# A change to a kernel

A Trainium2 kernel in Tile. Each change is traced through the code before it is run; then its result is given, and at the end why.

## The inputs

From the reference program:

~~~python
kernel_name = 'mk_adaln_attn_ffn_d1_seqx_r4_553b1d'
~~~

The reference program's inputs, by name, type and shape:

~~~text
x: float32 [8, 512, 256]
cond_1024: float32 [8, 256]
L0_cond_Wx: float32 [256, 256]
L0_cond_Wh: float32 [256, 256]
L0_cond_b: float32 [256]
L0_attn_A_log: float32 [64]
L0_attn_D: float32 [256]
L0_attn_C_re: float32 [256, 64]
L0_attn_C_im: float32 [256, 64]
L0_attn_log_dt: float32 [256]
L0_cond2_W_f: float32 [256, 256]
L0_cond2_b_f: float32 [256]
L0_cond2_W_i: float32 [256, 256]
L0_cond2_b_i: float32 [256]
L0_cond2_W_h: float32 [256, 256]
L0_cond2_b_h: float32 [256]
L0_ffn_router_w: float32 [256, 16]
L0_ffn_router_b: float32 [16]
L0_ffn_w_gate: float32 [16, 256, 352]
L0_ffn_w_up: float32 [16, 256, 352]
L0_ffn_w_down: float32 [16, 352, 256]
L0_ffn_sw_gate: float32 [256, 352]
L0_ffn_sw_up: float32 [256, 352]
L0_ffn_sw_down: float32 [352, 256]
~~~

## The kernel

This version passes the check below. Parts that the changes do not touch are left out, as marked.

~~~python
import numpy as np
from contextlib import ExitStack
import concourse.bass as bass
import concourse.tile as tile
from concourse import mybir
from concourse.masks import make_identity
F32 = mybir.dt.float32
F32R = mybir.dt.float32r
F16 = mybir.dt.float16
I32 = mybir.dt.int32
U32 = mybir.dt.uint32
AF = mybir.ActivationFunctionType
ALU = mybir.AluOpType
AX = mybir.AxisListType
PSUM = bass.MemoryType.PSUM
DRAM = bass.MemoryType.DRAM
B, T, D = 8, 512, 256
C, L, W, NCHEAP = 16, 32, 40, 20
NS = 64
CL = 64
GP = 16
NG = 128 // GP
E, F, CAP = 16, 352, 640
CARRY_TOL = 2e-6
WARM = 16
def body(tc, A, out, dbg=None):
    nc = tc.nc
    dbg = dbg or {}
    with ExitStack() as es:
        const = es.enter_context(tc.tile_pool(name="const", bufs=1))
        dram = es.enter_context(tc.tile_pool(name="dram", bufs=1, space=DRAM))
        ident = const.tile([128, 128], F32, name="ident")
        make_identity(nc, ident)
        idh = const.tile([128, 128], F16, name="idh")
        nc.vector.tensor_copy(idh, ident)
        h0T = const.tile([128, 2, B], F32, name="h0T")
        slab = es.enter_context(tc.tile_pool(name="slab", bufs=1))
# ... lines 38 to 41 left out
        if "x1" in dbg:
            nc.sync.dma_start(dbg["x1"].rearrange("(k p) b t -> p k b t", p=128), x1)
            return
        stage_ffn(tc, A, es, ident, h0T, x1, slab, dram, out, dbg)
def carry_differs(nc, pool, pt, ident, s0, end):
    df = pool.tile([128, 2, 120], F32, tag="df", name="df", bufs=1)
    nc.vector.tensor_tensor(df, s0[:, :, 8:128], end[:, :, 0:120], ALU.subtract)
    mx = pool.tile([128, 1], F32, tag="mx", name="mx", bufs=1)
    nc.vector.tensor_reduce(mx, df.rearrange("p k n -> p (k n)"), AX.X, ALU.max, apply_absolute_value=True)
    p = pt.tile([128, 512], F32, tag="pt", name="p")
    nc.tensor.transpose(p[0:1, 0:128], mx, ident)
    m1 = pool.tile([1, 1], F32, tag="m1", name="m1", bufs=1)
    nc.vector.tensor_reduce(m1, p[0:1, 0:128], AX.X, ALU.max)
    flag = pool.tile([1, 1], I32, tag="flag", name="flag", bufs=1)
    nc.vector.tensor_scalar(flag, m1, CARRY_TOL, None, ALU.is_gt)
    return flag
def stage_rnn_conv(tc, A, es, ident, idh, h0T, slab, dram, dbg):
    nc = tc.nc
    xp = es.enter_context(tc.tile_pool(name="xp", bufs=1))
    x32 = xp.tile([128, 2, L, 128], F32, name="x32")
    tabs = es.enter_context(tc.tile_pool(name="tabs", bufs=1))
    tw = es.enter_context(tc.tile_pool(name="tw", bufs=1))
    cst = es.enter_context(tc.tile_pool(name="cst", bufs=1))
    pt = es.enter_context(tc.tile_pool(name="pt", bufs=1, space=PSUM))
    NB = 3
    tab = [tabs.tile([128, 6, 2, GP * NS], F16, name=f"tab{i}") for i in range(NB)]
    xw = slab.tile([128, L, 2, 2, 128], F16, tag="A", name="xw")
    H = slab.tile([128, 2, T, 2, B], F16, tag="B", name="H")
    NA = W - L
    order = list(range(L - NA, L)) + list(range(0, L - NA))
    S = 256.0
    with ExitStack() as r:
        wk = r.enter_context(tc.tile_pool(name="wk", bufs=2))
        wp = r.enter_context(tc.tile_pool(name="wp", bufs=1))
        pr = r.enter_context(tc.tile_pool(name="pr", bufs=2, space=PSUM))
        pw = r.enter_context(tc.tile_pool(name="pw", bufs=3, space=PSUM))
# ... lines 78 to 82 left out
        wz = tw.tile([128, 256], F16, tag="t2", name="wz")
        nc.vector.memset(wz, 0.0)
        pz = pt.tile([128, 512], F32, tag="pt", name="pz")
        for _ in range(WARM):
            nc.tensor.matmul(pz[:, 0:256], wz[:, 0:128], wz, start=True, stop=True)
        def weight(nm, q, tag):
            w = tw.tile([128, 2, 256], F32, tag=tag, name="w")
            q.dma_start(w, A[nm].rearrange("(k p) n -> p k n", p=128))
            hi = wp.tile([128, 2, 256], F16, name="hi" + nm)
            lo = wp.tile([128, 2, 256], F16, name="lo" + nm)
            nc.vector.tensor_scalar(hi, w, S, None, ALU.mult)
            nc.vector.scalar_tensor_tensor(lo, w, S, hi, ALU.mult, ALU.subtract)
            return hi, lo
        wxh, wxl = weight("L0_cond_Wx", nc.scalar, "t1")
        bias = wp.tile([128, 2], F32, name="bias")
# ... lines 98 to 100 left out
        s0 = wp.tile([128, 2, 128], F32, name="s0")
        end = wp.tile([128, 2, 128], F32, name="end")
        def xprep():
            for g in range(L // 4):
                t0 = order[g * 4]
                xh = wk.tile([128, 2, 512], F16, tag="xh", name="xh")
                xl = wk.tile([128, 2, 512], F16, tag="xl", name="xl")
                for k in range(2):
                    xf = x32[:, k, t0:t0 + 4, :].rearrange("p t n -> p (t n)")
                    nc.vector.tensor_copy(xh[:, k, :], xf)
                    nc.vector.tensor_tensor(xl[:, k, :], xf, xh[:, k, :], ALU.subtract)
                yield
                for m in range(2):
                    p = pw.tile([128, 512], F32, tag="pw", name="pw")
                    seq = [(w, x, k) for (w, x) in ((wxh, xh), (wxl, xh), (wxh, xl)) for k in range(2)]
                    for n, (w, x, k) in enumerate(seq):
                        nc.tensor.matmul(p, w[:, k, m * 128:(m + 1) * 128], x[:, k, :], start=(n == 0), stop=(n == 5))
                    pv = p.rearrange("p (t n) -> p t n", t=4)
                    hi, lo = xw[:, t0:t0 + 4, 0, m, :], xw[:, t0:t0 + 4, 1, m, :]
                    nc.scalar.activation(hi, pv, AF.Identity, bias=bias[:, m:m + 1])
                    nc.vector.scalar_tensor_tensor(lo, pv, bias[:, m:m + 1], hi, ALU.add, ALU.subtract)
                    yield
        def state(full):
            st = []
            for z in range(2):
                hs = wk.tile([128, 2, 2, 64], F16, tag=f"hs{z}", name="hs")
                st.append((hs[:, 0], hs[:, 1], wk.tile([128, 2, 64], F32, tag=f"hf{z}", name="hf", bufs=1) if full else None))
            return st
        def state_H(t):
            st = []
            for z in range(2):
                hl = []
                for q in range(2):
                    o = H[:, q, L - 1 - t, :, :]
                    hl.append(bass.AP(tensor=o.tensor, offset=o.offset + (C - 1 - z * 8) * L * 16,
                                      ap=[list(o.ap[0]), [8, 2], [-16 * L, 8], [1, 8]]))
                st.append((hl[0], hl[1], wk.tile([128, 2, 64], F32, tag=f"hf{z}", name="hf", bufs=1)))
            return st
        pmm = InOrder(tc, nc.tensor.matmul)
        def lanes(v, lo):
            return v[:, :, lo:64] if len(v.shape) == 3 else v
        def step(tau, coff, hin, cheap, dst, keep=None):
            for z in range(2):
                lo, n = max(coff - z * 64, 0), 64 - max(coff - z * 64, 0)
                x0 = z * 64 + lo - coff
                ps = pr.tile([128, 2, 64], F32, tag=f"pr{z}", name="ps")
                seq = [(m, idh, xw[:, tau, q, m, x0:x0 + n]) for q in range(1 if cheap else 2) for m in range(2)]
                if hin is not None:
                    for w, q in [(whh, 0)] if cheap else [(whh, 0), (whl, 0), (whh, 1)]:
                        seq += [(m, w[:, k, m * 128:(m + 1) * 128], lanes(hin[z][q], lo)[:, k]) for k in range(2) for m in range(2)]
                for c, (m, w, v) in enumerate(seq):
                    pmm(ps[:, m, lo:64], w, v, start=(c == 0), stop=(c >= len(seq) - 2), skip_group_check=True)
                hi, low, hf = dst[z]
                like = lambda v: v.rearrange("p k (c b) -> p k c b", b=B) if len(hi.shape) == 4 else v
                nc.scalar.activation(lanes(hi, lo), like(ps[:, :, lo:64]), AF.Tanh, scale=1 / S)
                if hf is not None:
                    hv = keep[:, :, z * 64 + lo:z * 64 + 64] if keep is not None else hf[:, :, lo:64]
                    nc.scalar.activation(hv, ps[:, :, lo:64], AF.Tanh, scale=1 / S)
                    nc.vector.tensor_tensor(lanes(low, lo), like(hv), lanes(hi, lo), ALU.subtract)
        def main_phase(side=None):
            st = state(False)
            for z in range(2):
                src = s0[:, :, z * 64:(z + 1) * 64]
                nc.vector.tensor_copy(st[z][0], src)
                nc.vector.tensor_tensor(st[z][1], src, st[z][0], ALU.subtract)
            for t in range(L):
                nx = state_H(t)
                step(t, 0, st, False, nx, end if t == L - 1 else None)
                st = nx
                if side is not None:
                    side(t)
        prep = xprep()
        for _ in range(3):
            next(prep)
        tables = None
        steps = [(L - NA + w, 16) for w in range(NA)] + [(w, 8) for w in range(L)]
        st = None
        for n, (tau, coff) in enumerate(steps):
            next(prep, None)
            if n == 0:
                whh, whl = weight("L0_cond_Wh", nc.scalar, "t2")
            if n == 4:
                tables = s4d_tables(tc, A, cst, pt, ident, tab, dram)
                table_values, place = tables[0:2]
            if n > 4 and n % 10 == 5 and n // 10 < NB:
                hl = table_values(n // 10, tw, True)
                if n > 10:
                    nc.gpsimd.memset(tab[n // 10].rearrange("p a h n -> p (a h n)").bitcast(F32), 0.0)
                place(n // 10, hl, tab[n // 10])
            nx = state(n + 1 >= NCHEAP)
            if n == NA - 1:
                nc.vector.tensor_copy(nx[0][0][:, :, 8:16], h0T)
            step(tau, coff, st, n < NCHEAP, nx, s0 if n == len(steps) - 1 else None)
            st = nx
        nc.vector.tensor_copy(s0[:, :, 0:8], h0T)
        table_values, place, dec, mask = tables
        hl3 = []
        main_phase(lambda t: hl3.append(table_values(3, tw, True)) if t == 2 else None)
        flag = carry_differs(nc, wk, pt, ident, s0, end)
        fv = nc.values_load(flag[0:1, 0:1], min_val=0, max_val=1)
        with tc.If(fv > 0):
# ... lines 202 to 204 left out
    if "u" in dbg:
        uo = dbg["u"]
        for hl in range(2):
            for k in range(2):
                nc.sync.dma_start(uo[hl, k * 128:(k + 1) * 128], H[:, hl, :, k])
        return None
    U = slab.tile([128, 128, 2, 64], F16, tag="A", name="U")
    with ExitStack() as r:
        pu = r.enter_context(tc.tile_pool(name="pu", bufs=4, space=PSUM))
        n = 0
        for b in range(B):
            for hl in range(2):
                pp = pu.tile([128, 8, 128], F16, tag="pu", name="pp")
# ... lines 218 to 221 left out
                if n % 2 == 0:
                    nc.scalar.copy(U[:, :, hl, b * 8:(b + 1) * 8], src)
                else:
                    nc.vector.tensor_copy(U[:, :, hl, b * 8:(b + 1) * 8], src)
                n += 1
    Y = U.rearrange("p q l n -> p q (l n)").bitcast(F32)
    with ExitStack() as r:
        pg = r.enter_context(tc.tile_pool(name="pg", bufs=2, space=PSUM))
        py = r.enter_context(tc.tile_pool(name="py", bufs=2, space=PSUM))
        cw = r.enter_context(tc.tile_pool(name="cw", bufs=2))
        tw2 = r.enter_context(tc.tile_pool(name="tw2", bufs=1))
        t3 = slab.tile([128, 6, 2, GP * NS], F16, tag="B", name="t3")
        tab = tab + [t3]
        NB += 1
        fl = lambda t: t.rearrange("p q b c -> p (q b c)")
        nc.vector.memset(t3[:, 0:3], 0.0)
        nc.gpsimd.memset(t3[:, 3:6], 0.0)
        place(3, hl3[0], t3)
        vals = {4: table_values(4, tw2, False), 5: table_values(5, tw, False)}
        for g in range(NG * 2):
# ... lines 242 to 245 left out
            G = pg.tile([128, 8, 64], F32, tag="pg", name="G")
            Yp = py.tile([128, 8, 8, 8], F32, tag="py", name="Yp")
# ... lines 248 to 250 left out
            dm = cw.tile([128, 8, 8, 8], F32, tag="dm", name="dm")
            nc.gpsimd.tensor_tensor(dm, dec[:, g * 8:g * 8 + 8].unsqueeze(2).unsqueeze(3).broadcast_to([128, 8, 8, 8]),
                                    mask.unsqueeze(1).unsqueeze(1).broadcast_to([128, 8, 8, 8]), ALU.mult)
            S_ = cw.tile([128, 8, 8, 8], F32, tag="S", name="S")
            nc.vector.tensor_tensor_scan(fl(S_), fl(dm), G.rearrange("p q n -> p (q n)"), 0.0, ALU.mult, ALU.add)
            R = cw.tile([128, 2, 8, 8, 7], F16, tag="R", name="R")
            Sv = S_.rearrange("p q b c -> p (q b) c")[:, :, 0:7]
            Rv = R.rearrange("p l q b c -> p l (q b) c")
            nc.scalar.copy(Rv[:, 0], Sv)
            nc.vector.tensor_tensor(Rv[:, 1], Sv, Rv[:, 0], ALU.subtract)
            for q in range(8):
                yv = Yp[:, q].rearrange("p b c -> p (b c)")
                for n, (a, l) in enumerate(((0, 0), (1, 0), (0, 1))):
                    nc.tensor.matmul(yv, tv[:, a, q], U[:, g * 8 + q, l, :], start=(q == 0 and n == 0), stop=False, skip_group_check=True)
            for q in range(8):
                for n, (a, l) in enumerate(((0, 0), (1, 0), (0, 1))):
                    nc.tensor.matmul(Yp[:, q, :, 1:8], qv[:, a, q], R[:, l, q], start=False, stop=(n == 2), skip_group_check=True)
            nc.scalar.copy(Y[:, g * 8:(g + 1) * 8, :], Yp.rearrange("p q b c -> p q (b c)"))
            if z == 1 and gg + NB < NG:
                place(gg + NB, vals.pop(gg + NB), tb)
                if gg + NB + 2 < NG:
                    vals[gg + NB + 2] = table_values(gg + NB + 2, tw if gg % 2 else tw2, False)
        x1 = slab.tile([128, 2, B, T], F32, tag="B", name="x1")
        px = r.enter_context(tc.tile_pool(name="px", bufs=3, space=PSUM))
        xv = x32.rearrange("p k t (c r b) -> p k b c r t", r=2, b=B)
        for b in range(B):
            for c4 in range(2):
                p = px.tile([128, 4, 2, 64], F32, tag="px", name="p")
                for j in range(4):
                    nc.tensor.transpose(p[:, j].rearrange("p h t -> p (h t)"), Y[:, :, b * 8 + c4 * 4 + j], ident)
                for k in range(2):
                    nc.vector.tensor_tensor(
                        x1[:, k, b, c4 * 256:(c4 + 1) * 256].rearrange("p (c r t) -> p c r t", c=4, r=2),
                        p[:, :, k, :].rearrange("p c (r t) -> p c r t", r=2),
                        xv[:, k, b, c4 * 4:c4 * 4 + 4], ALU.add)
    return x1
def s4d_tables(tc, A, cst, pt, ident, tab, dram):
    nc = tc.nc
    dtp = cst.tile([128, 128], F32, name="dtp")
    dtrow = cst.tile([128, 128], F32, name="dtrow")
    arow = cst.tile([128, NS], F32, name="arow")
    acol = cst.tile([128, 1], F32, name="acol")
    ct = cst.tile([128, 128], F32, name="ct")
    dcol = cst.tile([128, 2], F32, name="dcol")
# ... lines 295 to 306 left out
    dec = cst.tile([128, 128], F32, name="dec")
    nc.scalar.activation(dec, dta, AF.Exp, scale=-float(CL))
    tcol = cst.tile([128, NS], F32, name="tcol")
    nc.gpsimd.iota(tcol, [[1, NS]], base=1, channel_multiplier=0, allow_small_or_imprecise_dtypes=True)
    ri = cst.tile([128, 1], I32, name="ri")
    nc.gpsimd.iota(ri, [[0, 1]], base=0, channel_multiplier=1)
    nc.vector.tensor_scalar(ri, ri, 1, None, ALU.arith_shift_right)
    scol = cst.tile([128, 1], F32, name="scol")
    nc.vector.tensor_copy(scol, ri)
    nc.vector.tensor_scalar(scol, scol, -1.0, None, ALU.mult)
    ones2 = cst.tile([128, 2], F16, name="ones2")
# ... lines 318 to 320 left out
    mask = cst.tile([128, 8], F32, name="mask")
    nc.vector.memset(mask, 1.0)
    nc.vector.memset(mask[:, 0:1], 0.0)
    clear = lambda t: t.rearrange("p a h n -> p (a h n)").bitcast(F32)
    nc.gpsimd.memset(clear(tab[0]), 0.0)
    k0 = cst.tile([128, 2], F32, name="k0")
    one2 = cst.tile([128, 2], F32, name="one2")
    nc.vector.tensor_copy(one2, ones2)
    p = pt.tile([128, 512], F32, tag="pt", name="p")
    nc.tensor.matmul(p[:, 0:2], ct, one2, start=True, stop=True)
    nc.vector.tensor_tensor(k0, p[:, 0:2], dcol, ALU.add)
    k0hl = cst.tile([128, 2, 2], F16, name="k0hl")
    nc.vector.tensor_copy(k0hl[:, 0, :], k0)
    nc.vector.tensor_tensor(k0hl[:, 1, :], k0, k0hl[:, 0, :], ALU.subtract)
    KR = 2 * CL + 1
    kd = dram.tile([NG, 2, 2, KR, GP], F16, name="kd")
# ... lines 337 to 340 left out
    def table_values(g, tw, early):
        f2 = lambda v: v.rearrange("p a b -> p (a b)")
        sub = nc.gpsimd.tensor_tensor if early else nc.vector.tensor_tensor
        cp = nc.vector.tensor_copy if early else nc.scalar.copy
        hl = tw.tile([128, 4, GP * NS], F16, tag="hl", name="hl")
        h4 = hl.rearrange("p a (n q) -> p a n q", q=GP)
        for z in range(2):
            ps = slice(g * GP + z * 8, g * GP + z * 8 + 8)
            bp = lambda v: v[:, ps].unsqueeze(1).broadcast_to([128, NS, 8])
            bn = lambda v: v.unsqueeze(2).broadcast_to([128, NS, 8])
            ph, pl, qh, ql = (h4[:, a, :, z * 8:z * 8 + 8] for a in range(4))
            t2 = tw.tile([128, NS, 8], F32, tag="t2", name="t2")
# ... lines 353 to 355 left out
            cp(qh, t2)
            sub(ql, t2, qh, ALU.subtract)
        pk = pt.tile([128, GP, 2], F32, tag="pt", name="pk")
        qv = hl.rearrange("p a (t q) -> p a q t", q=GP)
# ... lines 360 to 362 left out
        kh = tw.tile([CL, 2, 2, GP], F16, tag="kh", name="kh")
        pkv = pk[0:CL].rearrange("p q h -> p h q")
        nc.vector.tensor_copy(kh[:, :, 0, :], pkv)
        nc.vector.tensor_tensor(kh[:, :, 1, :], pkv, kh[:, :, 0, :], ALU.subtract)
        nc.sync.dma_start(kd[g, :, :, CL + 1:KR, :].rearrange("h l t q -> t (h l) q"), kh.rearrange("p h l q -> p (h l) q"))
        for z in range(2):
            ps = slice(g * GP + z * 8, g * GP + z * 8 + 8)
            ph, pl = (h4[:, a, :, z * 8:z * 8 + 8] for a in range(2))
            t1 = tw.tile([128, NS, 8], F32, tag="t1", name="t1")
# ... lines 372 to 374 left out
            cp(ph, t1)
            sub(pl, t1, ph, ALU.subtract)
        return hl
    def place(g, hl, dst):
        for h in range(2):
            nc.sync.dma_start(dst[h::2, 0:2, h, :], hl[h::2, 0:2])
            nc.sync.dma_start(dst[h * 64:(h + 1) * 64, 2:4, h, :], hl[h * 64:(h + 1) * 64, 2:4])
            sl = kd[g, h, 0].rearrange("t q -> (t q)")[0:CL * GP]
            ap = bass.AP(tensor=sl.tensor, offset=sl.offset + GP, ap=[[GP, 64], [KR * GP, 2], [1, CL * GP]])
            nc.sync.dma_start(dst[h::2, 4:6, h, :], ap)
    return table_values, place, dec, mask
class InOrder:
    def __init__(self, tc, fn, last=None):
        self.tc, self.fn, self.last = tc, fn, last if last is not None else []
    @classmethod
    def joined(cls, other, fn):
        return cls(other.tc, fn, other.last)
    def __call__(self, *args, **kw):
        ins = self.fn(*args, **kw)
        if self.last:
            self.tc.add_manual_dep(ins.ins, self.last.pop().ins.name, mybir.DependencyInfo(mybir.DependencyClass.NoSync, mybir.DependencyReason.DATA),
                                   reason="table sets of ScalarE in turn")
        self.last.append(ins)
        return ins
def split_r(copy, tt, hi, lo, src):
    copy(hi, src)
    tt(lo, src, hi.bitcast(F32), ALU.subtract)
def stage_mlp(nc, fg, wg, wu, wd):
    r = [fg.tile([128, 2, F], F32, tag=tag, name="r") for tag in "fg"] + [fg.tile([128, 3, 256], F32, tag="f", name="r")]
    for t, w in zip(r, (wg, wu)):
        nc.sync.dma_start(t, w.rearrange("(k p) f -> p k f", p=128))
    nc.sync.dma_start(r[2][:, 0:2, :], wd[0:256, :].rearrange("(k p) d -> p k d", p=128))
    nc.sync.dma_start(r[2][0:96, 2, :], wd[256:352, :])
    return r
def weight_tiles(wsp):
    return ([wsp.tile([128, 2, 2, F], F32R, tag=t, name=t) for t in ("gh", "gl")]
            + [wsp.tile([128, 3, 256], F32R, tag=t, name=t) for t in ("dh", "dl")])
def split_mlp(r, W, copy, tt):
    gh, gl, dh, dl = W
    for gu in range(2):
        for k in range(2):
            split_r(copy, tt, gh[:, k, gu], gl[:, k, gu], r[gu][:, k])
            yield
    for n, k in ((128, slice(0, 2)), (96, slice(2, 3))):
        split_r(copy, tt, dh[:n, k], dl[:n, k], r[2][:n, k])
        yield
def prep_mlp(nc, fg, wsp, wg, wu, wd):
    W = weight_tiles(wsp)
    for _ in split_mlp(stage_mlp(nc, fg, wg, wu, wd), W, nc.scalar.copy, nc.vector.tensor_tensor):
        pass
    return W
FCH = ((0, 128), (128, 128), (256, 96))
def gate_up(nc, pgu, wk, W, xh, xl, n, acth, actl, o0, q, tags, side=None):
    gh, gl = W[0], W[1]
    for j, (f0, fw) in enumerate(FCH):
        pq = []
        for gu in range(2):
            p = pgu.tile([128, 512], F32, tag=tags[gu], name="p")
            c = 0
            for k in range(2):
                for (w, x) in ((gh, xh), (gl, xh), (gh, xl)):
                    q.mm(p[:fw, :n], w[:, k, gu, f0:f0 + fw], x[:, k, :], start=(c == 0), stop=(c == 5))
                    c += 1
            pq.append(p)
        sg = wk.tile([128, 512], F32, tag="sg", name="sg")
        q.act(sg[:fw, :n], pq[0][:fw, :n], AF.Silu)
        ac = sg
        q.tt(ac[:fw, :n], sg[:fw, :n], pq[1][:fw, :n], ALU.mult)
        q.copy(acth[:fw, j, o0:o0 + n], ac[:fw, :n])
        q.tt(actl[:fw, j, o0:o0 + n], ac[:fw, :n], acth[:fw, j, o0:o0 + n].bitcast(F32), ALU.subtract)
        if side:
            side(j)
class Free:
    def __init__(self, nc, act=None):
        self.mm, self.tp = nc.tensor.matmul, nc.tensor.transpose
        self.act, self.copy, self.tt = act or nc.scalar.activation, nc.scalar.copy, nc.vector.tensor_tensor
class Queues:
    def __init__(self, tc):
        nc = tc.nc
        self.mm = InOrder(tc, nc.tensor.matmul)
        self.tp = InOrder.joined(self.mm, nc.tensor.transpose)
        self.act = InOrder(tc, nc.scalar.activation)
        self.copy = InOrder.joined(self.act, nc.scalar.copy)
        self.tt = InOrder(tc, nc.vector.tensor_tensor)
        self.pool = InOrder(tc, nc.gpsimd.indirect_dma_start)
def down(mm, p, W, acth, actl, o0, stop):
    dh, dl = W[2], W[3]
    c = 0
    for j, (f0, fw) in enumerate(FCH):
        for (a, w) in ((acth, dh), (acth, dl), (actl, dh)):
            mm(p, a[:fw, j, o0:o0 + 128], w[:fw, j, :], start=(c == 0), stop=(stop and c == 8))
            c += 1
NT = B * T // 128
TRASH = B * T
def stage_ffn(tc, A, es, ident, h0T, x1, slab, dram, out, dbg):
    nc = tc.nc
    wsp = es.enter_context(tc.tile_pool(name="wsp", bufs=1))
    fg = es.enter_context(tc.tile_pool(name="fg", bufs=4))
    cs = es.enter_context(tc.tile_pool(name="cs2", bufs=1))
    hidT = slab.tile([128, 2, B, T], F32, tag="A", name="hidT")
    hidd = dram.tile([TRASH + 128, D], F32, name="hidd")
    rw = cs.tile([128, 2, E], F32, name="rw")
    nc.sync.dma_start(rw, A["L0_ffn_router_w"].rearrange("(k p) e -> p k e", p=128))
    rb = cs.tile([128, E], F32, name="rb")
    nc.gpsimd.dma_start(rb, A["L0_ffn_router_b"].partition_broadcast(128))
    ioh = cs.tile([128, 128], F16, name="ioh")
    nc.gpsimd.iota(ioh, [[1, 128]], base=0, channel_multiplier=0, allow_small_or_imprecise_dtypes=True)
    ioe = cs.tile([128, E], F32, name="ioe")
    nc.gpsimd.iota(ioe, [[1, E]], base=0, channel_multiplier=0, allow_small_or_imprecise_dtypes=True)
    pcol = cs.tile([128, 1], F32, name="pcol")
    nc.gpsimd.iota(pcol, [[0, 1]], base=0, channel_multiplier=1, allow_small_or_imprecise_dtypes=True)
    tri = cs.tile([128, 128], F16, name="tri")
    nc.vector.tensor_scalar(tri, ioh, pcol, None, ALU.is_gt)
    ones = cs.tile([128, 128], F16, name="ones")
    nc.vector.memset(ones, 1.0)
    p2048 = cs.tile([128, 1], F32, name="p2048")
    nc.vector.tensor_scalar(p2048, pcol, 2048.0, None, ALU.add)
    tokv = cs.tile([128, NT], F32, name="tokv")
    nc.gpsimd.iota(tokv[:, 0:NT // 2], [[128, NT // 2]], base=-2048, channel_multiplier=1, allow_small_or_imprecise_dtypes=True)
    nc.gpsimd.iota(tokv[:, NT // 2:NT], [[128, NT // 2]], base=1, channel_multiplier=1, allow_small_or_imprecise_dtypes=True)
    one32 = cs.tile([128, 1], F32, name="one32")
    nc.vector.memset(one32, 1.0)
    one32 = one32.broadcast_to([128, T])
    acc = cs.tile([128, E], F16, name="acc")
    nc.vector.memset(acc, 0.0)
    with tc.tile_pool(name="zp", bufs=1) as zp:
        zrow = zp.tile([128, D], F32, name="zrow")
# ... lines 502 to 504 left out
    idx = cs.tile([128, E * CAP // 128], I32, name="idx")
    wsl = cs.tile([128, E * CAP // 128], F32, name="wsl")
    arms = cs.tile([1, E], I32, name="arms")
    with ExitStack() as s2:
        W0 = _gates_and_shared(tc, A, s2, ident, h0T, x1, hidT, hidd, out, cs, fg, wsp,
                          (rw, rb, ioh, ioe, p2048, tri, ones, tokv, one32, acc, idx, wsl, arms), dbg)
    if "hidT" in dbg:
        nc.sync.dma_start(dbg["hidT"].rearrange("(k p) b t -> p k b t", p=128), hidT)
        return
    _experts(tc, A, ident, hidd, out, fg, wsp, slab, W0, idx, wsl, arms)
def _gates_and_shared(tc, A, es, ident, h0T, x1, hidT, hidd, out, cs, fg, wsp, K, dbg):
    nc = tc.nc
    rw, rb, ioh, ioe, p2048, tri, ones, tokv, one32, acc, idx, wsl, arms = K
    GROUPS = [(0,), (1, 2), (3, 4), (5, 6), (7,)]
    gwp = es.enter_context(tc.tile_pool(name="gwp", bufs=1))
    onp = es.enter_context(tc.tile_pool(name="onp", bufs=1))
    sm = es.enter_context(tc.tile_pool(name="sm", bufs=1))
    wk = es.enter_context(tc.tile_pool(name="wk2", bufs=1))
    wk2 = es.enter_context(tc.tile_pool(name="wk3", bufs=2))
    swp = es.enter_context(tc.tile_pool(name="swp", bufs=1))
    pg = es.enter_context(tc.tile_pool(name="pg2", bufs=4, space=PSUM))
    pd = es.enter_context(tc.tile_pool(name="pd", bufs=2, space=PSUM))
    prt = es.enter_context(tc.tile_pool(name="prt", bufs=1, space=PSUM))
    pmap = es.enter_context(tc.tile_pool(name="pmap", bufs=1, space=PSUM))
    gw = {}
    for nm in "fih":
        hi = gwp.tile([128, 2, 256], F32R, name="gwh" + nm)
        lo = gwp.tile([128, 2, 256], F32R, name="gwl" + nm)
        tmp = fg.tile([128, 2, 256], F32, tag="g", name="gtmp")
        nc.sync.dma_start(tmp, A["L0_cond2_W_" + nm].rearrange("(k p) h -> p k h", p=128))
        for k in range(2):
            split_r(nc.scalar.copy, nc.vector.tensor_tensor, hi[:, k], lo[:, k], tmp[:, k])
        gw[nm] = (hi, lo)
    gb = gwp.tile([128, 3, 2], F32, name="gb")
    for j, nm in enumerate("fih"):
        nc.sync.dma_start(gb[:, j, :], A["L0_cond2_b_" + nm])
    SW = []
    mp = pmap.tile([128, 240], F32, name="mp")
    fl = lambda t: t.rearrange("p a b -> p (a b)")
    tact = InOrder(tc, nc.scalar.activation)
    tload = InOrder.joined(tact, nc.scalar.preload_act_table_set)
    state = {}
    def gates_a(b):
        xh = wk2.tile([128, 2, T], F32R, tag="xh", name="xh")
        xl = wk2.tile([128, 2, T], F32R, tag="xl", name="xl")
        nc.scalar.copy(xh, x1[:, :, b, :])
        nc.gpsimd.tensor_tensor(xl, x1[:, :, b, :], xh.bitcast(F32), ALU.subtract)
        def mm(nm, m):
            p = pg.tile([128, T], F32, tag="pg", name="p")
            hi, lo = gw[nm]
            c = 0
            for (w, x) in ((hi, xh), (lo, xh), (hi, xl)):
                for k in range(2):
                    nc.tensor.matmul(p, w[:, k, m * 128:(m + 1) * 128], x[:, k, :], start=(c == 0), stop=(c == 5))
                    c += 1
            return p
        f = fg.tile([128, 2, T], F32, tag="f", name="f")
        g = fg.tile([128, 2, T], F32, tag="g", name="g")
# ... lines 563 to 570 left out
    def gates_b1(bs):
        for b in bs:
            f, g = state[b]
            tact(fl(g), fl(g), AF.Ln)
            tact(fl(f), fl(f), AF.Ln)
        for b in bs:
            f, g = state[b]
            for m in range(2):
                nc.gpsimd.tensor_tensor(f[:, m], f[:, m], g[:, m], ALU.subtract)
                nc.vector.tensor_tensor_scan(f[:, m], one32, f[:, m], 0.0, ALU.mult, ALU.add)
                nc.gpsimd.tensor_tensor(g[:, m, 1:T], g[:, m, 1:T], f[:, m, 0:T - 1], ALU.add)
    def gates_b2(bs):
        for b in bs:
            f, g = state[b]
            i = hidT[:, :, b, :]
            for m in range(2):
                tact(g[:, m], g[:, m], AF.Exp, bias=f[:, m, T - 1:T], scale=-1.0)
                nc.vector.tensor_tensor(i[:, m], i[:, m], g[:, m], ALU.mult)
                nc.vector.tensor_tensor_scan(g[:, m], one32, i[:, m], 0.0, ALU.mult, ALU.add)
            tact(fl(f), fl(f), AF.Exp)
            for m in range(2):
                nc.vector.scalar_tensor_tensor(i[:, m], f[:, m], h0T[:, m, b:b + 1], g[:, m], ALU.mult, ALU.add)
            del state[b]
    def hid_rows(b):
        for z in range(2):
            pq = pd.tile([128, 2, 2, 128], F32, tag="pt", name="pq")
            for j in range(2):
                for k in range(2):
                    nc.tensor.transpose(pq[:, j, k], hidT[:, k, b, (2 * z + j) * 128:(2 * z + j + 1) * 128], ident)
            ht = wk.tile([128, 2, 256], F32, tag="ht", name="ht")
            nc.scalar.copy(ht.rearrange("p j d -> p (j d)"), pq.rearrange("p j k d -> p (j k d)"))
            r0 = b * T + z * 256
            nc.sync.dma_start(hidd[r0:r0 + 256, :].rearrange("(j p) d -> p j d", p=128), ht)
    def route1(bs):
        NJ = 4 * len(bs)
        lp = prt.tile([128, NJ, E], F32, tag="lp", name="lp")
# ... lines 607 to 609 left out
        lg = sm.tile([128, NJ, E], F32, tag="lg", name="lg", bufs=2)
        nc.vector.tensor_tensor(lg, lp, rb.unsqueeze(1).broadcast_to([128, NJ, E]), ALU.add)
        mx = sm.tile([128, NJ, 8], F32, tag="mx", name="mx")
        mi = sm.tile([128, NJ, 8], U32, tag="mi", name="mi")
        for j in range(NJ):
            nc.vector.max(mx[:, j], lg[:, j])
            nc.vector.max_index(mi[:, j], mx[:, j], lg[:, j])
        nc.vector.tensor_tensor(lg, lg, mx[:, :, 0:1].broadcast_to([128, NJ, E]), ALU.subtract)
        pv = sm.tile([128, NJ, 2], F32, tag="pv", name="pv", bufs=2)
        nc.vector.tensor_tensor(pv, mx[:, :, 0:2], mx[:, :, 0:1].broadcast_to([128, NJ, 2]), ALU.subtract)
        ix = sm.tile([128, NJ, 2], F32, tag="ix", name="ix")
        nc.vector.tensor_copy(ix, mi[:, :, 0:2])
        oh = sm.tile([128, NJ * 2, E], F32, tag="oh", name="oh")
        nc.vector.tensor_tensor(oh, fl(ix).unsqueeze(2).broadcast_to([128, NJ * 2, E]),
                                ioe.unsqueeze(1).broadcast_to([128, NJ * 2, E]), ALU.is_equal)
        ohs = sm.tile([128, NJ, E], F16, tag="ohs", name="ohs")
        ov = oh.rearrange("p (j k) e -> p j k e", k=2)
        nc.vector.tensor_tensor(ohs, ov[:, :, 0], ov[:, :, 1], ALU.add)
        pp = prt.tile([128, NJ, E], F32, tag="lp", name="pp")
# ... lines 629 to 632 left out
        tot = sm.tile([128, E], F32, tag="tot", name="tot")
# ... lines 634 to 637 left out
        pos = sm.tile([128, NJ * 2], F32, tag="pos", name="pos")
        nc.vector.tensor_reduce(pos, oh, AX.X, ALU.add)
        ge = sm.tile([128, NJ * 2], F32, tag="ge", name="ge")
        nc.vector.tensor_scalar(ge, pos, CAP - 0.5, 20480.0, ALU.is_gt, ALU.mult)
        nc.vector.tensor_tensor(pos, pos, ge, ALU.add)
        nc.vector.scalar_tensor_tensor(pos, fl(ix), float(CAP), pos, ALU.mult, ALU.add)
        si = sm.tile([128, 2, NJ * 2], I32, tag="si", name="si")
        nc.vector.tensor_copy(si[:, 0], pos)
        nc.vector.tensor_scalar(si[:, 1], si[:, 0], 7, None, ALU.arith_shift_right)
        nc.vector.tensor_scalar(si[:, 0], si[:, 0], 127, None, ALU.bitwise_and)
        sf = sm.tile([128, 2, NJ * 2], F16, tag="sf", name="sf", bufs=2)
        nc.vector.tensor_copy(sf, si)
        return lg, pv, sf
    def route2(bs, st):
        lg, pv, sf = st
        NJ = 4 * len(bs)
        tact(fl(lg), fl(lg), AF.Exp)
        tact(fl(pv), fl(pv), AF.Exp)
        z = sm.tile([128, NJ, 1], F32, tag="z", name="z")
# ... lines 657 to 663 left out
        val = sm.tile([128, NJ * 2, 3], F16, tag="val", name="val")
        nc.vector.tensor_copy(val[:, :, 0].rearrange("p (j k) -> p j k", k=2),
                              tokv[:, bs[0] * 4:bs[0] * 4 + NJ].unsqueeze(2).broadcast_to([128, NJ, 2]))
        nc.vector.tensor_copy(val[:, :, 1], fl(pv))
        nc.vector.tensor_tensor(val[:, :, 2], fl(pv), val[:, :, 1], ALU.subtract)
        QH = 4
        for z in range(NJ * 2 // QH):
            qs = slice(z * QH, (z + 1) * QH)
            a1 = onp.tile([128, QH, 128], F16, tag="a1", name="a1")
            nc.vector.tensor_tensor(a1, ioh.unsqueeze(1).broadcast_to([128, QH, 128]),
                                    sf[:, 0, qs].unsqueeze(2).broadcast_to([128, QH, 128]), ALU.is_equal)
            o1 = onp.tile([128, QH, 80], F16, tag="o1", name="o1")
            nc.vector.tensor_tensor(o1, ioh[:, 0:80].unsqueeze(1).broadcast_to([128, QH, 80]),
                                    sf[:, 1, qs].unsqueeze(2).broadcast_to([128, QH, 80]), ALU.is_equal)
            b1 = onp.tile([128, QH, 3, 80], F16, tag="b1", name="b1")
            nc.vector.tensor_tensor(b1, o1.unsqueeze(2).broadcast_to([128, QH, 3, 80]),
                                    val[:, qs].unsqueeze(3).broadcast_to([128, QH, 3, 80]), ALU.mult)
            for q in range(QH):
                nc.tensor.matmul(mp, a1[:, q], b1[:, q].rearrange("p v c -> p (v c)"), start=(bs[0] == 0 and z == 0 and q == 0),
                                 stop=(bs[-1] == B - 1 and z == NJ * 2 // QH - 1 and q == QH - 1))
    def shared(b):
        hh = wk2.tile([128, 2, T], F32R, tag="xh", name="hh")
        hl = wk2.tile([128, 2, T], F32R, tag="xl", name="hl")
        nc.scalar.copy(hh, hidT[:, :, b, :])
        nc.vector.tensor_tensor(hl, hidT[:, :, b, :], hh.bitcast(F32), ALU.subtract)
        acth = wk2.tile([128, 3, T], F32R, tag="acth", name="acth")
        actl = wk2.tile([128, 3, T], F32R, tag="actl", name="actl")
        gate_up(nc, pg, wk2, SW, hh, hl, T, acth, actl, 0, Free(nc, tact), ("pg", "pg"))
        nc.gpsimd.tensor_tensor(x1[:, :, b, :], x1[:, :, b, :], hidT[:, :, b, :], ALU.add)
        for z in range(2):
            y = wk.tile([128, 2, 256], F32, tag="y", name="y")
            p = pd.tile([128, 2, 256], F32, tag="pt", name="p")
            for j in range(2):
                t0 = (2 * z + j) * 128
                tmm = InOrder(tc, nc.tensor.matmul) if j == 0 else tmm
                down(tmm, p[:, j], SW, acth, actl, t0, True)
                for k in range(2):
                    tmm(p[:, j, k * 128:(k + 1) * 128], x1[:, k, b, t0:t0 + 128], ident, start=False, stop=True, skip_group_check=True)
            nc.scalar.copy(y.rearrange("p j d -> p (j d)"), p.rearrange("p j d -> p (j d)"))
            r0 = b * T + z * 256
            nc.sync.dma_start(out[r0:r0 + 256, :].rearrange("(j p) d -> p j d", p=128), y)
    LNEXP = "natural_log_exp_and_others"
    rt = {}
    n = len(GROUPS)
    def gates(g):
        for b in GROUPS[g]:
            gates_a(b)
    def hidden(g):
        gates_b2(GROUPS[g])
        if g + 1 < n:
            gates_b1(GROUPS[g + 1])
        if g:
            route2(GROUPS[g - 1], rt.pop(g - 1))
        rt[g] = route1(GROUPS[g])
        for b in GROUPS[g]:
            hid_rows(b)
# ... lines 720 to 739 left out
    t0 = cs.tile([128, 80], F32, name="t0")
    t1 = cs.tile([128, 80], F32, name="t1")
# ... lines 742 to 748 left out
    ct = prt.tile([128, 2, 80], F32, tag="lp", name="ct")
    nc.tensor.matmul(ct[0:1, 0, 0:E], ones[:, 0:1], acc, start=True, stop=True)
    arm = cs.tile([1, E, NBK - 1], F32, name="arm")
    for z in range(NBK - 1):
        nc.vector.tensor_scalar(arm[:, :, z], ct[0:1, 0, 0:E], 128.5 + 128 * z, None, ALU.is_gt)
    armf = cs.tile([1, E], F32, name="armf")
# ... lines 755 to 757 left out
    pool_q = nc.gpsimd.indirect_dma_start
    rows = []
    for e in range(2):
        rows.append(row_tiles(fg))
        for j in range(NBK):
            gather(pool_q, hidd, idx, e * NBK + j, rows[e][j])
    for b in late + list(GROUPS[-1]):
        shared(b)
    return W0, rows, pool_q
NBK = CAP // 128
PRI = 1000
def row_tiles(fg):
    ra = fg.tile([128, 4, D], F32, tag="f", name="ra")
    rb = fg.tile([128, D], F32, tag="g", name="rb")
    return [ra[:, j] for j in range(4)] + [rb]
def gather(pool_q, hidd, idx, blk, row):
    pool_q(out=row, out_offset=None, in_=hidd[:, :],
           in_offset=bass.IndirectOffsetOnAxis(ap=idx[:, blk:blk + 1], axis=0))
AHEAD = 5
HD = 256
def _experts(tc, A, ident, hidd, out, fg, wsp, slab, W0, idx, wsl, arms):
    nc = tc.nc
    with ExitStack() as es:
        xe = es.enter_context(tc.tile_pool(name="xe", bufs=2))
        wso = es.enter_context(tc.tile_pool(name="wso", bufs=1))
        ap = es.enter_context(tc.tile_pool(name="ap", bufs=1))
        wk = es.enter_context(tc.tile_pool(name="wk4", bufs=2))
        yp = es.enter_context(tc.tile_pool(name="yp", bufs=6))
        gp = es.enter_context(tc.tile_pool(name="gp", bufs=AHEAD * NBK))
        pgu = es.enter_context(tc.tile_pool(name="pgu2", bufs=2, space=PSUM))
        pd = es.enter_context(tc.tile_pool(name="pd2", bufs=2, space=PSUM))
        ptt = es.enter_context(tc.tile_pool(name="ptt2", bufs=2, space=PSUM))
        def to_channels(rows, q):
            xh = xe.tile([128, 2, CAP], F32R, tag="xh", name="xh")
            xl = xe.tile([128, 2, CAP], F32R, tag="xl", name="xl")
            for j in range(NBK):
                p = ptt.tile([128, 2, 128], F32, tag="pt", name="p")
                for k in range(2):
                    q.tp(p[:, k, :], rows[j][:, k * 128:(k + 1) * 128], ident)
                sl = slice(j * 128, (j + 1) * 128)
                q.copy(xh[:, :, sl], p)
                q.tt(xl[:, :, sl], p, xh[:, :, sl].bitcast(F32), ALU.subtract)
                yield xh, xl
        def stage(e):
            return stage_mlp(nc, fg, *(A["L0_ffn_w_" + nm][e] for nm in ("gate", "up", "down"))) if e < E else None
        def third():
            n = (2 * 2 * F, 3 * 256)
            w = slab.tile([128, 2 * sum(n)], F32R, tag="A", name="w3")
            o = (0, n[0], 2 * n[0], 2 * n[0] + n[1], 2 * sum(n))
            v = [w[:, o[i]:o[i + 1]] for i in range(4)]
            return [t.rearrange("p (k g f) -> p k g f", k=2, g=2) for t in v[:2]] + [t.rearrange("p (k d) -> p k d", k=3) for t in v[2:]]
        def tiles(e):
            return third() if e % 3 == 2 else weight_tiles((wsp, wso)[e % 3])
        W0, rows, pool_q = W0
        free = Free(nc)
        def ask(e, j, fn):
            if e < E and j < NBK:
                gather(fn, hidd, idx, e * NBK + j, rows[e][j])
        _, arm = nc.values_load_multi_w_load_instructions(arms[0:1, :], min_val=0, max_val=NBK - 1)
        for x in to_channels(rows[0], free):
            pass
        Ws = {0: W0, 1: tiles(1)}
        for _ in split_mlp(stage(1), Ws[1], free.copy, free.tt):
            pass
        staged = stage(2)
        for e in range(2, AHEAD):
            rows.append([gp.tile([128, D], F32, tag="rows", name="r") for _ in range(NBK)])
            for j in range(NBK):
                ask(e, j, pool_q)
        for e in range(E):
            xh, xl = x
            W = Ws.pop(e)
            act = [[ap.tile([128, 3, n], F32R, tag=f"act{z}{h}", name="act") for h in range(2)] for z, n in enumerate((HD, CAP - HD))]
            def up(c0, c1, q, side=None):
                z = c0 >= HD
                gate_up(nc, pgu, wk, W, xh[:, :, c0:c1], xl[:, :, c0:c1], c1 - c0, act[z][0], act[z][1], c0 - HD * z, q, ("gu0", "gu1"), side)
            def block(j, q):
                z = j * 128 >= HD
                p = pd.tile([128, 256], F32, tag="pd", name="p")
                down(q.mm, p, W, act[z][0], act[z][1], j * 128 - HD * z, True)
                y = yp.tile([128, D], F32, tag="y", name="y")
                blk = e * NBK + j
                q.act(y, p, AF.Copy, scale=wsl[:, blk:blk + 1])
                q.pool(out=out[:, :], out_offset=bass.IndirectOffsetOnAxis(ap=idx[:, blk:blk + 1], axis=0),
                       in_=y, in_offset=None, compute_op=ALU.add)
            q = Queues(tc)
            turn = to_channels(rows[e + 1], q) if e + 1 < E else iter(())
            def side(j):
                nonlocal x
                for _ in range((1, 2, 2)[j]):
                    x = next(turn, x)
            up(0, HD, q, side)
            now, staged = staged, stage(e + 3)
            if e + 2 < E:
                Ws[e + 2] = tiles(e + 2)
            if e + AHEAD < E:
                rows.append([gp.tile([128, D], F32, tag="rows", name="r") for _ in range(NBK)])
            for z in tc.Switch({nc.tensor.engine: arm[e], nc.scalar.engine: arm[e], nc.vector.engine: arm[e], nc.gpsimd.engine: arm[e]}, NBK):
                q = Queues(tc)
                sp = split_mlp(now, Ws[e + 2], q.copy, q.tt) if e + 2 < E else iter(())
                if z > 1:
                    next(sp, None)
                    next(sp, None)
                    up(HD, (z + 1) * 128, q)
                ask(e + AHEAD, 0, q.pool)
                for j in range(z + 1):
                    block(j, q)
                    next(sp, None)
                    ask(e + AHEAD, j + 1, q.pool)
                for j in range(z + 2, NBK):
                    ask(e + AHEAD, j, q.pool)
                for _ in sp:
                    pass
_INS = ['x', 'cond_1024', 'L0_cond_Wx', 'L0_cond_Wh', 'L0_cond_b', 'L0_attn_A_log', 'L0_attn_D', 'L0_attn_C_re',
        'L0_attn_log_dt', 'L0_cond2_W_f', 'L0_cond2_b_f', 'L0_cond2_W_i', 'L0_cond2_b_i', 'L0_cond2_W_h',
        'L0_cond2_b_h', 'L0_ffn_router_w', 'L0_ffn_router_b', 'L0_ffn_w_gate', 'L0_ffn_w_up', 'L0_ffn_w_down',
        'L0_ffn_sw_gate', 'L0_ffn_sw_up', 'L0_ffn_sw_down']
def laid_out(inputs):
    r = {k: np.asarray(inputs[k]) for k in _INS}
    r["x"] = r["x"].reshape(B, C, L, D).transpose(3, 2, 1, 0).reshape(D, L, C * B)
    r["cond_1024"] = r["cond_1024"].reshape(B, 2, 128).transpose(2, 1, 0)
    r["L0_attn_C_re"] = r["L0_attn_C_re"].reshape(2, 128, NS).transpose(0, 2, 1).reshape(128, 128)
    for nm in ("L0_cond_b", "L0_attn_D", "L0_cond2_b_f", "L0_cond2_b_i", "L0_cond2_b_h"):
        r[nm] = r[nm].reshape(2, 128).T
    for nm in ("L0_cond2_W_f", "L0_cond2_W_i", "L0_cond2_W_h"):
        r[nm] = r[nm].T
    return {k: np.ascontiguousarray(v) for k, v in r.items()}
def kernel(**inputs):
    import concourse.bacc as bacc
# ... lines 887 to 889 left out
    for name, a in laid_out(inputs).items():
        arrays[f"in_{name}_dram"] = a
        aps[name] = nc.dram_tensor(f"in_{name}_dram", a.shape, mybir.dt.from_np(a.dtype), kind="ExternalInput").ap()
    out = nc.dram_tensor("out_dram", (B * T + 128, D), F32, kind="ExternalOutput").ap()
    with tile.TileContext(nc, schedule_with_timeline_sim=True) as tc:
        body(tc, aps, out)
    r = run_bass_kernel_spmd(nc, [arrays], core_ids=[0])
    return r.results[0]["out_dram"][:B * T].reshape(B, T, D)
~~~

## The check

Each version is built for the chip and then run in the instruction-level simulator with its race detector on. The run must end, and the outputs must be finite and agree with the reference within bounds. A version can fail by a data race, a semaphore race, a deadlock, NaN or inf, wrong values, a read of memory that it has not written, or a refusal by the build. The simulator fills memory that was never written with NaN and refuses most reads of bytes that still belong to an earlier tile. Tile gives a tile its slot at its first write; tiles of one tag take their slots in the order in which the code first writes them, while other ready work may be reordered; a deadlock over slots is found when the kernel is built.

## Change 1, to the kernel above

~~~diff
--- before.py
+++ after.py
@@ -787,17 +787,15 @@
         pgu = es.enter_context(tc.tile_pool(name="pgu2", bufs=2, space=PSUM))
         pd = es.enter_context(tc.tile_pool(name="pd2", bufs=2, space=PSUM))
         ptt = es.enter_context(tc.tile_pool(name="ptt2", bufs=2, space=PSUM))
-        def to_channels(rows, q):
-            xh = xe.tile([128, 2, CAP], F32R, tag="xh", name="xh")
-            xl = xe.tile([128, 2, CAP], F32R, tag="xl", name="xl")
-            for j in range(NBK):
-                p = ptt.tile([128, 2, 128], F32, tag="pt", name="p")
-                for k in range(2):
-                    q.tp(p[:, k, :], rows[j][:, k * 128:(k + 1) * 128], ident)
-                sl = slice(j * 128, (j + 1) * 128)
-                q.copy(xh[:, :, sl], p)
-                q.tt(xl[:, :, sl], p, xh[:, :, sl].bitcast(F32), ALU.subtract)
-                yield xh, xl
+        def xtiles():
+            return [xe.tile([128, 2, CAP], F32R, tag=t, name=t) for t in ("xh", "xl")]
+        def to_channels(x, j, row, q):
+            p = ptt.tile([128, 2, 128], F32, tag="pt", name="p")
+            for k in range(2):
+                q.tp(p[:, k, :], row[:, k * 128:(k + 1) * 128], ident)
+            xh, xl = (t[:, :, j * 128:(j + 1) * 128] for t in x)
+            q.copy(xh, p)
+            q.tt(xl, p, xh.bitcast(F32), ALU.subtract)
         def stage(e):
             return stage_mlp(nc, fg, *(A["L0_ffn_w_" + nm][e] for nm in ("gate", "up", "down"))) if e < E else None
         def third():
@@ -814,8 +812,9 @@
             if e < E and j < NBK:
                 gather(fn, hidd, idx, e * NBK + j, rows[e][j])
         _, arm = nc.values_load_multi_w_load_instructions(arms[0:1, :], min_val=0, max_val=NBK - 1)
-        for x in to_channels(rows[0], free):
-            pass
+        x = xtiles()
+        for j in range(2):
+            to_channels(x, j, rows[0][j], free)
         Ws = {0: W0, 1: tiles(1)}
         for _ in split_mlp(stage(1), Ws[1], free.copy, free.tt):
             pass
@@ -841,12 +840,15 @@
                 q.pool(out=out[:, :], out_offset=bass.IndirectOffsetOnAxis(ap=idx[:, blk:blk + 1], axis=0),
                        in_=y, in_offset=None, compute_op=ALU.add)
             q = Queues(tc)
-            turn = to_channels(rows[e + 1], q) if e + 1 < E else iter(())
-            def side(j):
-                nonlocal x
-                for _ in range((1, 2, 2)[j]):
-                    x = next(turn, x)
-            up(0, HD, q, side)
+            last = e + 1 == E
+            nx = None if last else xtiles()
+            if last:
+                up(0, 128, q)
+                up(128, HD, q)
+                block(0, q)
+            else:
+                up(0, HD, q, lambda j: to_channels(nx, j, rows[e + 1][j], q) if j < 2 else None)
+            x = nx
             now, staged = staged, stage(e + 3)
             if e + 2 < E:
                 Ws[e + 2] = tiles(e + 2)
@@ -854,13 +856,23 @@
                 rows.append([gp.tile([128, D], F32, tag="rows", name="r") for _ in range(NBK)])
             for z in tc.Switch({nc.tensor.engine: arm[e], nc.scalar.engine: arm[e], nc.vector.engine: arm[e], nc.gpsimd.engine: arm[e]}, NBK):
                 q = Queues(tc)
+                if last:
+                    for j in range(2, z + 1):
+                        to_channels((xh, xl), j, rows[e][j], q)
+                    for j in range(2, z + 1):
+                        up(j * 128, (j + 1) * 128, q)
+                        block(j - 1, q)
+                    if z:
+                        block(z, q)
+                    continue
                 sp = split_mlp(now, Ws[e + 2], q.copy, q.tt) if e + 2 < E else iter(())
-                if z > 1:
-                    next(sp, None)
-                    next(sp, None)
-                    up(HD, (z + 1) * 128, q)
                 ask(e + AHEAD, 0, q.pool)
+                for j in range(2, z + 1):
+                    to_channels((xh, xl), j, rows[e][j], q)
                 for j in range(z + 1):
+                    if j == 1 and z > 1:
+                        next(sp, None)
+                        up(HD, (z + 1) * 128, q)
                     block(j, q)
                     next(sp, None)
                     ask(e + AHEAD, j + 1, q.pool)
~~~

### Trace

1. The diff, hunk by hunk.
 - `to_channels` changes from a generator over five blocks into a call for one block. The xh/xl pair (`xe`, bufs=2) now comes from `xtiles()`. The PSUM tag `pt` in `ptt2` is unchanged.
 - Before the loop, only blocks 0 and 1 of `rows[0]` are transposed.
 - In the loop, `nx = xtiles()` is filled with blocks 0 and 1 of `rows[e + 1]` during `up(0, HD)`. Expert 15 instead splits its `up` and runs `block(0, q)` before the Switch.
 - In the Switch, arm z transposes blocks 2..z of `rows[e]`, and `up(HD, ...)` moves after `block(0)`. Expert 15 has its own arm body. The reads of `rows[e][2..4]` (pools `fg` and `gp`) therefore move into the arms of Switch e.

2. Operands of the new transposes. `q.tp` reads a [128,128] fp32 slice of SBUF and writes [128,128] into PSUM. The tile p is 2*128*4 = 1024 B, inside one 2 KiB bank. The copy reads PSUM and writes `xh[:, :, j*128:(j+1)*128]`, shape [128,2,128]. The subtract has one PSUM input and one SBUF input, which VectorE takes. The name `xh` inside `to_channels` is local, so it does not rebind the loop's `xh`. These shapes and engines close legally.

3. Are all x columns written before they are read? Expert 0: blocks 0 and 1 are written before the loop, and `up(0, 256)` reads columns 0..255. Arm 2 writes block 2 and then runs `up(256, 384)`. Arm 4 writes blocks 2, 3 and 4 and then runs `up(256, 640)`. Arms 0 and 1 read nothing above 255. Middle expert 7: its pair was filled by expert 6's side callback at j=0 and j=1 (the third trip returns None), and `x = nx` hands it on. Expert 15: `nx` is None and is never used. Each arm covers its own range.

4. Does the last expert cover each block once? Arm 0: the loops are empty, and block 0 was done outside. Arm 1: `if z: block(1)`. Arm 2: `up(256,384)`, `block(1)`, `block(2)`. Arm 4: j=2,3,4 run blocks 1,2,3, and then block 4 runs. For the acts, `c0=128` gives z False and offset 128, while `c0=256` gives z True and offset 0. Every index matches `block`'s `j * 128 - HD * z`.

5. The other arms: does `sp` still finish? There are 4 gate/up yields and 2 down yields, and the closing `for _ in sp` drains whatever remains. `Ws[e + 2]` is read by matmuls only in a later expert. In arm 4, `up(HD, ...)` comes at j==1 before `block(1)`; `block(2)` has the first matmul that reads act[1]. This order is sound.

6. Slots of `xe`: two per tag. Expert e's pair is now live through Switch e, and the e+1 pair is first written before that Switch, making two. Pair e+2 is first written after Switch e. The slots fit exactly.

7. Slots of `fg`, bufs=4 per tag. How long does tag `f` hold each tile? `row_tiles` takes one `f` tile (`ra`, blocks 0..3) and one `g` tile. `stage_mlp` takes `f`, `g`, `f`. First writes in code order for `f`: ra0, ra1, s1a, s1b, s2a, s2b, then in expert 0 s3a, s3b (`stage(e + 3)`).
 - Before the change, ra0's last read preceded stage(1), and ra1's last read was in expert 0's side callback. At stage(3) only s2a and s2b were live, so 2 + 2 = 4.
 - After the change, `rows[0][2]` and `rows[0][3]` are views of ra0 and are read by `to_channels((xh, xl), j, rows[e][j], q)` inside Switch 0. ra1 is read inside Switch 1.
 - s1a and s1b are released by the split before the loop, and s2a and s2b take their slots. The four slots are now ra0, ra1, s2a, s2b.

8. `now, staged = staged, stage(e + 3)` at e=0 issues DMAs into s3a and s3b before Switch 0. Which release can serve s3a? ra0 is released after arms of Switch 0. s2a and s2b are `now`, read by `split_mlp(now, ...)` in those same arms. ra1 is released after arms of Switch 1. None of the four has its last accessor before the Switch. A conditional block is scheduled as one discrete unit. If work written before it must come before it, s3a waits for a slot that only the Switch frees. Tag `g` holds rb0, rb1, s2 and s3, exactly 4, so `g` closes.

9. Could the s3 DMAs be moved behind Switch 0 as independent work, so that step 8 resolves? The printed code does not settle this, so the `gp` pool is tested as well, because there the cycle would lie inside one unit. `gp` has AHEAD*NBK = 25 slots. Experts 2, 3 and 4 take 15. Switch 0 gathers expert 5's rows (20) and Switch 1 gathers expert 6's (25). At e=2, the arms ask for expert 7's rows.
 - Before the change, all five tiles of `rows[2]` had been read in expert 1, so five slots were free.
 - After the change, only `rows[2][0]` and `rows[2][1]` are finished before Switch 2. The tiles `rows[2][2..4]` have readers in arms 2, 3 and 4.

10. Arm 0 of Switch 2 by hand: `ask(7, 0)` takes the slot of `rows[2][0]`, `block(0)` runs, `ask(7, 1)` takes the slot of `rows[2][1]`, and then `for j in range(z + 2, NBK)` asks for j=2. Live tiles: `rows[2][2..4]` 3, rows 3..6 20, `rows[7][0..1]` 2, a total of 25. The 26th needs `rows[2][2]` released. A release depends on all accessors, and those include arms 2 to 4 of this same Switch. Arm 0 cannot wait for its sibling arms. In arm 4 the transpose of block 2 precedes `ask(7, 2)`, but the release of `rows[2][2]` depends on all accessors, those in the other arms too. Moving stage DMAs around the Switch does not help here.

11. Do the left-out parts bear on this? The missing lines of `kernel`, `body`, `stage_ffn` and the rest do not set the bufs of `fg` or `gp`, which are printed, nor the readers, which are printed too.

12. Races and values: Tile orders the moved reads through its dependencies, and the indices agree, so nothing else competes. Two slot cycles stand: `fg` tag `f` at expert 0 (six tiles needed, four slots), and `gp` at expert 2 (26 needed, 25 slots). Both come from row tiles now living into the Switch. The first is met at expert 0's stage(3), the second inside arm 0 of Switch 2. The forecast is a deadlock over slots, found when the kernel is built. The remaining doubt is whether Tile handles releases separately per arm and lets staged loads cross a Switch.

Verdict before the run: it deadlocks (chance of passing: 6 in 100).

### Result

The version deadlocked.

~~~text
DeadlockException: Deadlock detected!
Tile r_12557 (needed by I-12560, InstDMACopy from kernel.py::405) is waiting for a slot of tag 'g' of pool 'fg' (bufs=4); all of that tag's slots are held by r_10607, r_11258, r_11906, r_9956.
Tile r_11257 (needed by I-11260, InstDMACopy from kernel.py::405) is waiting for a slot of tag 'f' of pool 'fg' (bufs=4); all of that tag's slots are held by r_10606, r_10608, r_9955, r_9957.
Tile r_10617 (needed by I-10622, BassTileSwitchBlock from kernel.py::857) is waiting for a slot of tag 'rows' of pool 'gp' (bufs=25); only 21 of that tag's slots are held (by r_9176, r_9177, r_9178, r_9196, r_9197, r_9198, r_9214, r_9215, r_9216, r_9217, r_9218, r_9315, r_9316, r_9317, r_9318, r_9319, r_9966, r_9967, r_9968, r_9969, r_9970), but this control-flow block can't start until as many are free as its body uses.
If the tiles on a line above must be live at the same time, raise bufs= for their tag or give some of them another tag.
  line 906, in kernel: with tile.TileContext(nc, schedule_with_timeline_sim=True) as tc:
~~~

## Trying a fix

Steps 9 and 10 found it. In the third message line, r_10617 is rows[7]; Switch 2 needs five free 'rows' slots. 21 of gp's 25 are held, since rows[3][0..1] are released too. 21 + 5 = 26, so one more slot suffices; both fg waits come downstream.

~~~diff
--- before.py
+++ after.py
@@ -784,5 +784,5 @@
         wk = es.enter_context(tc.tile_pool(name="wk4", bufs=2))
         yp = es.enter_context(tc.tile_pool(name="yp", bufs=6))
-        gp = es.enter_context(tc.tile_pool(name="gp", bufs=AHEAD * NBK))
+        gp = es.enter_context(tc.tile_pool(name="gp", bufs=AHEAD * NBK + 1))
         pgu = es.enter_context(tc.tile_pool(name="pgu2", bufs=2, space=PSUM))
         pd = es.enter_context(tc.tile_pool(name="pd2", bufs=2, space=PSUM))
~~~

In the steady state, rows[e] and rows[e + 1] hold three tiles each, three further experts hold 15, and Switch e adds five: exactly 26. The fg waits concern later stages and should clear once Switch 2 runs. The slot costs 1 KiB per partition; the printed expert pools total about 204 KiB of 208, so it likely fits. A count with no spare slot is the main risk. Chance of passing: 82 in 100.

The patched version passed the check.

The patched version passed the check and was not run on a chip. One slot more cures the fault, and both `fg` waits went with it. It keeps the whole change and adds no order; it gives up 1 KiB per partition. "the printed expert pools total about 204 KiB" is false: the pools opened in `_experts` hold about 87 KiB, and 204 needs `slab`, `wsp`, `fg`, `const` and an estimate for `cs2`.

## Why change 1 failed

The rule is in the message: a control-flow block "can't start until as many are free as its body uses". Tiles whose last reads are inside that block are not free before it, so they count beside those that it first writes. The old code transposed all of `rows[e + 1]` before the Switch, which left 15 of the 25 slots held and 10 free.

On a chip. The build stops while the instructions are being ordered, so no program exists and nothing reaches a chip.

On a chip. The build stops while the instructions are being ordered, so no program exists and nothing reaches a chip.

The trace in hindsight. The forecast was right. Steps 9 and 10 decided it, with the `gp` shortage at Switch 2.

Step 12 is false: "Two slot cycles stand: `fg` tag `f` at expert 0". There is one. Stage(3)'s loads can wait until Switch 0 frees slots, since the only staged weights that Switch 0 reads are stage(2)'s, and its row reads are of `ra0` and `rb0`, which are already loaded. The message shows `f` stalled several stages later. This settles the doubt in step 8 and at the start of step 9: the patched version leaves `fg` as it was and passes.

Step 10 is false: "rows 3..6 20". It is 18, because expert 2's `side` has released `rows[3][0..1]`. The 26th tile is block 4 of `rows[7]`, not block 2. The block also needs its five slots free before it starts.

Step 9 is false: "so five slots were free". Ten were.

To carry over. When reads of prefetched tiles move into a control-flow block that also first-writes new tiles of their tag, add every tile of that tag still held at the block's start to the slots that its body needs for its new tiles, and compare the sum with `bufs`. Before calling a load written ahead of the block part of a cycle, check whether the block needs that load.
